# A change to a kernel

A Trainium2 kernel in raw Bass. Each change is traced through the code before it is run; then its result is given, and at the end why.

## The kernel

This version passes the check below. Lines that stand in the diff are not repeated here, as marked.

~~~python
from contextlib import ExitStack
import concourse.bass as bass
from concourse import mybir
F32 = mybir.dt.float32
BF16 = mybir.dt.bfloat16
U32 = mybir.dt.uint32
ALU = mybir.AluOpType
ACT = mybir.ActivationFunctionType
AX_X = mybir.AxisListType.X
PATCH = 16
TOPK = 2
# ... lines 12 to 31 stand in the diff
        def sem(name):
            return ctx.enter_context(nc.semaphore(name))
        def bc(ap, shape):
            return ap.to_broadcast(shape)
        xk = sb("xk", [P, HALVES, CH, HT])
        tokwb_sb = sb("tokwb_sb", [P, CH * D + 1])
# ... lines 38 to 76 stand in the diff
        e_sb = sb("e_sb", [TT, HALVES, NT, TT])
        ssum = sb("ssum", [TT, HALVES, NT])
        srec = sb("srec", [TT, HALVES, NT])
        vs = sb("vs", [TT, HALVES, NT, D])
        sq = sb("sq", [TT, HALVES, 3, NT, D])
        var = sb("var", [TT, HALVES, 3, NT])
        lnv = sb("lnv", [TT, HALVES, 3, NT])
        rstd = sb("rstd", [TT, HALVES, 3, NT])
# ... lines 85 to 100 stand in the diff
        fin = sb("fin", [TT, HALVES, NT, D])
# ... lines 102 to 133 stand in the diff
        sq_ready = [sem(f"sq_ready{k}") for k in range(3)]
        var_ready = [sem(f"var_ready{k}") for k in range(3)]
# ... lines 136 to 149 stand in the diff
        @block.sync
        def _(sp):
            sp.dma_start(tokwb_sb[:, :], tokw).then_inc(tokw_in, 16)
# ... lines 153 to 168 stand in the diff
                act.wait_ge(h_psum, h + 1)
                nc.scalar.activation(hT[:, h, :], p_h[h], ACT.Identity, bias=tok_b).then_inc(h_ready, 1)
            def exps(h):
                act.wait_ge(smax_ready, h + 1)
                for t in range(NT):
                    nc.scalar.activation(e_sb[:, h, t, :], p_s[h][:, t, :], ACT.Exp, bias=nsmax[:, h, t:t + 1],
                                         accum_out=ssum[:, h, t:t + 1]).then_inc(e_ready, 1)
            def squares(h, k, src):
                nc.scalar.activation(sq[:, h, k, :, :], src, ACT.Square, scale=D ** -0.5).then_inc(sq_ready[k], 1)
            def inverse_deviation(h, k):
                act.wait_ge(var_ready[k], h + 1)
                nc.scalar.activation(lnv[:, h, k, :], var[:, h, k, :], ACT.Ln, bias=eps_t[:, :]).then_inc(ln_ready[k], 1)
                act.wait_ge(ln_ready[k], h + 1)
# ... lines 182 to 213 stand in the diff
            nc.scalar.activation(a2[:, :, :], bc(p_a.unsqueeze(1), [P, 2, D]), ACT.Copy, scale=SCALE).then_inc(a_ready, 1)
            act.wait_ge(tokw_in, 16)
# ... lines 216 to 247 stand in the diff
                dve.wait_ge(t_psum, h + 1)
                nc.vector.tensor_copy(tT[:, h, :], p_t[h]).then_inc(t_ready, 1)
            def softmax_max(h):
                dve.wait_ge(s_psum, h + 1)
                nc.vector.tensor_reduce(nsmax[:, h, :], p_s[h], AX_X, ALU.max, negate=True).then_inc(smax_ready, 1)
            def values(h):
                dve.wait_ge(e_ready, NT * (h + 1))
                nc.vector.reciprocal(srec[:, h, :], ssum[:, h, :]).then_inc(srec_ready, 1)
                dve.wait_ge(srec_ready, h + 1)
                dve.wait_ge(v_psum, h + 1)
                nc.vector.tensor_tensor(vs[:, h, :, :], p_v[h], bc(srec[:, h, :].unsqueeze(2), [TT, NT, D]),
                                        ALU.mult).then_inc(vs_ready, 1)
            def variance(h, k):
                dve.wait_ge(sq_ready[k], h + 1)
                nc.vector.tensor_reduce(var[:, h, k, :], sq[:, h, k, :, :], AX_X, ALU.add).then_inc(var_ready[k], 1)
            def norm1_out(h):
                dve.wait_ge(rstd_ready[0], h + 1)
                shape = [TT, NT, 2, D]
                nc.vector.tensor_tensor(y1d[:, h, :, :, :], bc(p_y[h].unsqueeze(2), shape),
                                        bc(rstd[:, h, 0, :].unsqueeze(2).unsqueeze(3), shape),
# ... lines 268 to 288 stand in the diff
                nc.vector.tensor_tensor(hot[:, h, :, :, :], bc(iota_e[:, :].unsqueeze(1).unsqueeze(1), shape),
                                        bc(topi[:, h, :, 0:TOPK].unsqueeze(3), shape),
                                        ALU.is_equal).then_inc(hot_ready, 1)
                dve.wait_ge(gden_ready, h + 1)
                nc.vector.reciprocal(gw[:, h, :, 0], gden[:, h, :]).then_inc(gw0_ready, 1)
                dve.wait_ge(gw0_ready, h + 1)
                nc.vector.tensor_tensor(gw[:, h, :, 1], gw[:, h, :, 1], gw[:, h, :, 0], ALU.mult).then_inc(gw_ready, 1)
                dve.wait_ge(gw_ready, h + 1)
                dve.wait_ge(hot_ready, h + 1)
# ... lines 298 to 315 stand in the diff
            def norm3_out(h):
# ... lines 317 to 398 stand in the diff
            variance(1, 2)
            norm3_out(1)
        @block.tensor
        def _(pe):
            def embed(h, j):
                pe.wait_ge(x_in[h][j], 16)
                for c in range(*X_PARTS[j]):
                    half = slice(D * (c % 2), D * (c % 2 + 1))
                    mm = nc.tensor.matmul(p_h[h][half, :], tokw_sb[:, c, :], xk[:, h, c, :],
                                          start=(c < 2), stop=(c >= CH - 2))
                if j == len(X_PARTS) - 1:
                    mm.then_inc(h_psum, 1)
            def mask_scores(h):
                nc.tensor.matmul(p_s[h], ident[:, :], bc(mask[:, :].unsqueeze(1), [TT, NT, TT]),
                                 start=True, stop=False, skip_group_check=True)
            def project(h):
                pe.wait_ge(h_ready, h + 1)
                nc.tensor.matmul(p_t[h], a2[:, :, :].rearrange("p a d -> p (a d)"), hT[:, h, :],
                                 start=True, stop=True).then_inc(t_psum, 1)
            def scores(h):
                pe.wait_ge(t_ready, h + 1)
                for t in range(NT):
                    cols = slice(TT * t, TT * (t + 1))
                    mm = nc.tensor.matmul(p_s[h][:, t, :], hT[:, h, cols], tT[:, h, cols],
                                          start=False, stop=True, skip_group_check=True)
                mm.then_inc(s_psum, 1)
            def value_rows(h):
                for t in range(NT):
                    mm = nc.tensor.matmul(p_v[h][:, t, :], hT[:, h, TT * t:TT * (t + 1)], wv2[:, :],
                                          start=True, stop=True)
# ... lines 429 to 435 stand in the diff
                for t in range(NT):
                    mm = nc.tensor.matmul(p_y[h][:, t, :], e_sb[:, h, t, :], vs[:, h, t, :],
                                          start=False, stop=True, skip_group_check=True)
                mm.then_inc(y_psum, 1)
            def y1_transpose(h):
                pe.wait_ge(y1_ready, h + 1)
                for t in range(NT):
# ... lines 443 to 568 stand in the diff
    import concourse.bacc as bacc
    from concourse.bass_utils import run_bass_kernel_spmd
    a = {k: np.asarray(v) for k, v in inputs.items()}
    x = a["x"]
    B, C, H, W = x.shape
    nh, nw = H // PATCH, W // PATCH
    D, K = a["L0_tok_W"].shape
    E, _, F = a["L0_ffn_w1"].shape
# ... lines 577 to 593 stand in the diff
    args = [nc.dram_tensor(k, v.shape, mybir.dt.from_np(v.dtype), kind="ExternalInput").ap()
            for k, v in arrays.items()]
    out = nc.dram_tensor("out", (B, nh * nw, D), F32, kind="ExternalOutput").ap()
    vit_tower(nc, *args, out)
    r = run_bass_kernel_spmd(nc, [arrays], core_ids=[0])
    return r.results[0]["out"]
~~~

## The check

Each version is built for the chip and then run in the instruction-level simulator with its race detector on. The run must end, and the outputs must be finite and agree with the reference within bounds. A version can fail by a data race, a semaphore race, a deadlock, NaN or inf, wrong values, a read of memory that it has not written, or a refusal by the build. The simulator fills memory that was never written with NaN and refuses most reads of bytes that still belong to an earlier tile. The race detector takes semaphore waits and drains, with what follows from them, as order. Queue order serves between TensorE's matmuls and transposes, except in the row-tile case below; on another engine it does not order a compute instruction's write after an earlier compute instruction's read, whatever the distance. It also counts as data races, when nothing orders them, two engines on one PSUM bank and 32-partition quadrant, reads included; two matmuls from different row tiles of one tiling mode into one bank and quadrant; and two Pool instructions in which different Q7 cores both read or both write the same 16 partitions, the cores being counted from each operand's start partition. A wait on an engine's compute instruction covers its earlier compute instructions. Most reads of SBUF or PSUM bytes last written under another tensor's name are refused, padding included.

## Change 1, to the kernel above

~~~diff
--- before.py
+++ after.py
@@ -12,20 +12,22 @@
 EPS = 1e-5
 MASKED = -1.0e10
 OTHER_IMAGE = -1.0e30
-FAR = 4096.0
 TABLES = "natural_log_exp_and_others"
 WARM = 8
-def vit_tower(nc: bass.Bass, x_kt, tokw, small, w1, w2b1, out):
+def vit_tower(nc: bass.Bass, x_kt, tokw, small, w1x, w2, out):
     P, HALVES, CH, HT = x_kt.shape
     D = small.shape[0]
-    PAIRS, F = w1.shape[1], w1.shape[2]
-    E = 2 * PAIRS
+    F, E = w2.shape[0], w2.shape[1] // D
+    PAIRS = E // 2
     N = out.shape[1]
     TT = 2 * N
     NT = HT // TT
     SCALE = float(D) ** -0.5
-    RING = 2
+    RING, GB = 2, 2
+    WG = 2
+    PG = PAIRS // WG
     assert P == 2 * D == F and NT * TT == HT and out.shape[0] * N == HALVES * HT and CH % 2 == 0
+    assert w1x.shape[0] == D + 1 and PG * F == 512
     with ExitStack() as ctx:
         def sb(name, shape, dt=F32):
             return ctx.enter_context(nc.sbuf_tensor(name, shape, dt))
@@ -38,39 +40,28 @@
         tokw_sb = tokwb_sb[:, 0:CH * D].rearrange("p (c d) -> p c d", c=CH)
         tok_b = tokwb_sb[:, CH * D:CH * D + 1]
         small_sb = sb("small_sb", [D, small.shape[1]])
-        w1_sb = sb("w1_sb", [P, PAIRS, F])
-        w2b1_sb = sb("w2b1_sb", [F, E * D + E])
-        w2_sb = w2b1_sb[:, 0:E * D].rearrange("f (e d) -> f e d", e=E)
-        b1_sb = w2b1_sb[:, E * D:E * D + E]
-        wq, wk, wv = (small_sb[:, D * k:D * (k + 1)] for k in range(3))
-        o = 3 * D
-        b2 = small_sb[0:E, o:o + D]
-        o += D
-        gate_w = small_sb[:, o:o + E]
-        o += E
-        gamma, beta = (small_sb[:, o + k:o + k + 1] for k in range(2))
-        gate_b = small_sb[0:E, o + 2:o + 3]
-        steps = sb("steps", [1, P])
-        minus = sb("minus", [1, P])
-        minus2 = sb("minus2", [1, P])
-        ones = sb("ones", [1, P])
-        first = sb("first", [1, TT])
-        second = sb("second", [1, TT])
-        first_far = sb("first_far", [1, TT])
-        second_far = sb("second_far", [1, TT])
+        w1x_sb = sb("w1x_sb", [D + 1, E * F + E])
+        w1x_v = w1x_sb[:, 0:E * F].rearrange("k (r p f) -> k r p f", r=2, p=PAIRS)
+        gatex = w1x_sb[:, E * F:E * F + E]
+        w2_sb = sb("w2_sb", [F, E, D])
+        wq, wk, wv, b2 = (small_sb[:, D * k:D * (k + 1)] for k in range(4))
+        gamma, beta = (small_sb[:, 4 * D + k:4 * D + k + 1] for k in range(2))
         ident = sb("ident", [TT, TT])
-        cen2 = sb("cen2", [P, D])
+        cc2 = sb("cc2", [P, 2, D])
+        cen2, cgc2 = cc2[:, 0, :], cc2[:, 1, :]
+        cenb = sb("cenb", [D + 1, D])
         mask = sb("mask", [TT, TT])
-        other = sb("other", [TT, TT])
         iota_e = sb("iota_e", [TT, E])
         eps_t = sb("eps_t", [TT, 1])
+        one_t = sb("one_t", [P, 1])
         zeros = sb("zeros", [P, 512], BF16)
+        sel = sb("sel", [P, PAIRS // 2, 2, D])
         gcen = sb("gcen", [D, D])
         a2 = sb("a2", [P, 2, D])
         wv2 = sb("wv2", [P, D])
-        cgc2 = sb("cgc2", [P, D])
-        rows = sb("rows", [TT, D + E])
-        betac, gbias = rows[:, 0:D], rows[:, D:D + E]
+        betac = sb("betac", [TT, D])
+        gate_c = sb("gate_c", [D, E])
+        w1c = sb("w1c", [P, PAIRS, F])
         hT = sb("hT", [P, HALVES, HT])
         tT = sb("tT", [P, HALVES, HT])
         nsmax = sb("nsmax", [TT, HALVES, NT])
@@ -85,16 +76,15 @@
         y1d = sb("y1d", [TT, HALVES, NT, 2, D])
         yb = sb("yb", [TT, HALVES, NT, D])
         y1T = sb("y1T", [P, HALVES, HT])
-        lg = sb("lg", [TT, HALVES, NT, E])
         top = sb("top", [TT, HALVES, NT, 8])
         topi = sb("topi", [TT, HALVES, NT, 8], U32)
         gd = sb("gd", [TT, HALVES, NT])
         gw = sb("gw", [TT, HALVES, NT, TOPK])
         gden = sb("gden", [TT, HALVES, NT])
         hot = sb("hot", [TT, HALVES, NT, TOPK, E])
-        g = sb("g", [TT, HALVES, NT, E])
-        gT = sb("gT", [E, HALVES, HT])
-        gb = sb("gb", [P, HALVES, E, HT])
+        g = sb("g", [TT, HALVES, NT, 2, D])
+        gT = sb("gT", [P, HALVES, HT])
+        xg = sb("xg", [P, HALVES, PAIRS, HT])
         hid = sb("hid", [F, HALVES, E, HT])
         moe = sb("moe", [P, HALVES, HT])
         y3 = sb("y3", [TT, HALVES, NT, D])
@@ -102,32 +92,30 @@
         banks = ctx.enter_context(nc.psum_tensor("banks", [P, 8, 512], F32))
         def tiles(bank, width):
             return banks[0:TT, bank, 0:NT * width].rearrange("p (t d) -> p t d", t=NT)
+        p_a, p_wv, p_cgc, p_betac = banks[:, 5, 0:D], banks[:, 6, 0:D], banks[:, 7, 0:D], banks[0:TT, 7, D:2 * D]
         p_h = [banks[:, b, 0:HT] for b in (0, 4)]
         p_t = [banks[:, b, 0:HT] for b in (1, 5)]
         p_s = [tiles(b, TT) for b in (2, 6)]
         p_v = [tiles(b, D) for b in (3, 7)]
-        p_y = [tiles(b, D) for b in (0, 4)]
-        p_yT = [banks[:, b, 0:HT] for b in (1, 5)]
-        p_lg = [tiles(b, E) for b in (2, 6)]
-        p_gT = [banks[0:E, b, 0:HT] for b in (5, 7)]
+        p_gate = banks[0:D, 1, 0:E]
+        p_w1 = [banks[:, b, :] for b in (2, 3)]
+        p_y = [tiles(b, D) for b in (0, 7)]
+        p_yT = [banks[:, b, 0:HT] for b in (1, 7)]
+        p_lg = [tiles(b, E) for b in (2, 7)]
+        p_gT = [banks[:, b, 0:HT] for b in (4, 7)]
+        p_gb = [banks[:, b, 0:HT] for b in (5, 6)]
         p_hid = banks[:, 0:4, 0:HT]
-        p_moe = [banks[:, b, 0:HT] for b in (5, 6)]
-        p_c = [tiles(b, D) for b in (4, 5)]
-        p_cg = [tiles(b, D) for b in (7, 4)]
-        p_a, p_wv, p_cgc = banks[:, 5, 0:D], banks[:, 6, 0:D], banks[:, 7, 0:D]
-        p_rows = banks[0:TT, 7, D:2 * D + E]
-        p_apart, p_iota = banks[0:TT, 6, D:D + TT], banks[0:TT, 6, D + TT:D + TT + E]
-        p_apart2 = banks[:, 6, D + TT + E:2 * D + TT + E]
+        p_moe = [banks[:, b, 0:HT] for b in (4, 7)]
+        p_cc = [tiles(b, 2 * D) for b in (4, 5)]
         X_PARTS = tuple((c, c + 2) for c in range(0, CH, 2))
         x_in = [[sem(f"x_in{h}{c}") for c in range(len(X_PARTS))] for h in range(HALVES)]
         tokw_in, small_in, w1_in, w2_in = (sem(n) for n in ("tokw_in", "small_in", "w1_in", "w2_in"))
-        zeros_ready, eps_ready = sem("zeros_ready"), sem("eps_ready")
-        steps_ready, rows_ready, apart_psum, other_ready = (
-            sem(n) for n in ("steps_ready", "rows_ready", "apart_psum", "other_ready"))
-        cen_ready, ident_ready, iota_ready, below_ready, mask_ready, gcen_ready = (
-            sem(n) for n in ("cen_ready", "ident_ready", "iota_ready", "below_ready", "mask_ready", "gcen_ready"))
-        a_psum, wv_psum, late_psum = sem("a_psum"), sem("wv_psum"), sem("late_psum")
-        a_ready, wv_ready, late_ready = sem("a_ready"), sem("wv_ready"), sem("late_ready")
+        zeros_ready, filled, consts, cenb_ready, g_zero, sel_ready = (
+            sem(n) for n in ("zeros_ready", "filled", "consts", "cenb_ready", "g_zero", "sel_ready"))
+        gcen_ready, a_psum, wv_psum, cgc_psum = (sem(n) for n in ("gcen_ready", "a_psum", "wv_psum", "cgc_psum"))
+        a_ready, wv_ready, cgc_ready = sem("a_ready"), sem("wv_ready"), sem("cgc_ready")
+        gate_psum, gate_ready, w1_psum, w1_ready = (
+            sem(n) for n in ("gate_psum", "gate_ready", "w1_psum", "w1_ready"))
         h_psum, h_ready, t_psum, t_ready = sem("h_psum"), sem("h_ready"), sem("t_psum"), sem("t_ready")
         s_psum, smax_ready, e_ready, srec_ready = sem("s_psum"), sem("smax_ready"), sem("e_ready"), sem("srec_ready")
         v_psum, vs_ready, y_psum = sem("v_psum"), sem("vs_ready"), sem("y_psum")
@@ -136,14 +124,13 @@
         ln_ready = [sem(f"ln_ready{k}") for k in range(3)]
         rstd_ready = [sem(f"rstd_ready{k}") for k in range(3)]
         y1_ready, yb_ready, yT_psum, yT_ready = sem("y1_ready"), sem("yb_ready"), sem("yT_psum"), sem("yT_ready")
-        lg_psum, lg_ready, top_ready, topi_ready = sem("lg_psum"), sem("lg_ready"), sem("top_ready"), sem("topi_ready")
+        lg_psum, top_ready, topi_ready = sem("lg_psum"), sem("top_ready"), sem("topi_ready")
         gd_ready, ge_ready, gden_ready, gw0_ready, gw_ready = (
             sem(n) for n in ("gd_ready", "ge_ready", "gden_ready", "gw0_ready", "gw_ready"))
         hot_ready, hotw_ready, g_ready, gT_psum, gT_ready = (
             sem(n) for n in ("hot_ready", "hotw_ready", "g_ready", "gT_psum", "gT_ready"))
-        gb_in = [[sem(f"gb_in{h}_{e}") for e in range(E)] for h in range(HALVES)]
-        hid_psum, hid_relu, hid_ready = sem("hid_psum"), sem("hid_relu"), sem("hid_ready")
-        moe_psum, moe_ready, c_psum, cg_psum = sem("moe_psum"), sem("moe_ready"), sem("c_psum"), sem("cg_psum")
+        gb_psum, xg_ready, hid_psum, hid_ready = sem("gb_psum"), sem("xg_ready"), sem("hid_psum"), sem("hid_ready")
+        moe_psum, moe_ready, cc_psum = sem("moe_psum"), sem("moe_ready"), sem("cc_psum")
         y3_ready, fin_ready, out_done = sem("y3_ready"), sem("fin_ready"), sem("out_done")
         out_v = out.rearrange("b n d -> (b n) d").rearrange("(h t p) d -> h p t d", h=HALVES, t=NT)
         block = ctx.enter_context(nc.Block())
@@ -153,16 +140,48 @@
             for h in range(HALVES):
                 for j, (c0, c1) in enumerate(X_PARTS):
                     sp.dma_start(xk[:, h, c0:c1, :], x_kt[:, h, c0:c1, :]).then_inc(x_in[h][j], 16)
-            sp.dma_start(w1_sb[:, :, :], w1).then_inc(w1_in, 16)
-            sp.dma_start(w2b1_sb[:, :], w2b1).then_inc(w2_in, 16)
-            for h in range(HALVES):
-                sp.wait_ge(gT_ready, h + 1)
-                for e in range(E):
-                    sp.dma_start(gb[:, h, e, :], bc(gT[e:e + 1, h, :].unsqueeze(1), [1, P, HT])).then_inc(gb_in[h][e], 16)
+            sp.dma_start(w1x_sb[:, :], w1x).then_inc(w1_in, 16)
+            sp.dma_start(w2_sb[:, :, :].rearrange("f e d -> f (e d)"), w2).then_inc(w2_in, 16)
             for h in range(HALVES):
                 sp.wait_ge(fin_ready, h + 1)
                 sp.dma_start(out_v[h], fin[:, h, :, :]).then_inc(out_done, 16)
             sp.wait_ge(out_done, 16 * HALVES)
+        @block.gpsimd
+        def _(pool):
+            nc.gpsimd.memset(cen2, -1.0 / D).then_inc(filled, 1)
+            nc.gpsimd.memset(ident[:, :], 0.0).then_inc(filled, 1)
+            nc.gpsimd.memset(mask[:, :], 0.0).then_inc(filled, 1)
+            nc.gpsimd.memset(cenb[:, :], -1.0 / D).then_inc(filled, 1)
+            nc.gpsimd.memset(eps_t[:, :], EPS).then_inc(consts, 1)
+            nc.gpsimd.memset(one_t[:, :], 1.0).then_inc(consts, 1)
+            nc.gpsimd.iota(iota_e[:, :], pattern=[[1, E]], base=0, channel_multiplier=0,
+                           allow_small_or_imprecise_dtypes=True).then_inc(consts, 1)
+            pool.wait_ge(filled, 4)
+            nc.gpsimd.affine_select(out=cen2, in_=cen2, compare_op=ALU.not_equal, fill=1.0 - 1.0 / D,
+                                    base=0, pattern=[[-1, D]], channel_multiplier=1).then_inc(filled, 1)
+            nc.gpsimd.affine_select(out=mask[:, :], in_=mask[:, :], compare_op=ALU.is_gt, fill=MASKED * SCALE,
+                                    base=0, pattern=[[-1, TT]], channel_multiplier=1).then_inc(filled, 1)
+            nc.gpsimd.affine_select(out=ident[:, :], in_=ident[:, :], compare_op=ALU.not_equal, fill=1.0,
+                                    base=0, pattern=[[-1, TT]], channel_multiplier=1).then_inc(consts, 1)
+            pool.wait_ge(filled, 6)
+            nc.gpsimd.affine_select(out=cen2, in_=cen2, compare_op=ALU.not_equal, fill=1.0 - 1.0 / D,
+                                    base=-D, pattern=[[-1, D]], channel_multiplier=1).then_inc(consts, 1)
+            nc.gpsimd.affine_select(out=mask[:, 0:N], in_=mask[:, 0:N], compare_op=ALU.is_ge, fill=OTHER_IMAGE,
+                                    base=N - 1, pattern=[[0, N]], channel_multiplier=-1).then_inc(consts, 1)
+            nc.gpsimd.affine_select(out=mask[:, N:TT], in_=mask[:, N:TT], compare_op=ALU.is_ge, fill=OTHER_IMAGE,
+                                    base=-N, pattern=[[0, N]], channel_multiplier=1).then_inc(consts, 1)
+            nc.gpsimd.affine_select(out=cenb[:, :], in_=cenb[:, :], compare_op=ALU.not_equal, fill=1.0 - 1.0 / D,
+                                    base=0, pattern=[[-1, D]], channel_multiplier=1).then_inc(cenb_ready, 1)
+            pool.wait_ge(cenb_ready, 1)
+            nc.gpsimd.memset(cenb[D:D + 1, :], 1.0 / D).then_inc(cenb_ready, 1)
+            pool.wait_ge(cenb_ready, 2)
+            nc.gpsimd.memset(g[:, :, :, :, :], 0.0).then_inc(g_zero, 1)
+            nc.gpsimd.memset(sel[:, :, :, :], 0.0).then_inc(sel_ready, 1)
+            for r in range(2):
+                pool.wait_ge(sel_ready, r + 1)
+                nc.gpsimd.affine_select(out=sel[:, :, :, :], in_=sel[:, :, :, :], compare_op=ALU.not_equal, fill=1.0,
+                                        base=-(D + 2) * r, pattern=[[-4, PAIRS // 2], [-1, 2], [0, D]],
+                                        channel_multiplier=1).then_inc(sel_ready, 1)
         @block.scalar
         def _(act):
             def tokens(h):
@@ -182,32 +201,33 @@
                 nc.scalar.activation(rstd[:, h, k, :], lnv[:, h, k, :], ACT.Exp, scale=-0.5).then_inc(rstd_ready[k], 1)
             def yT_copy(h):
                 act.wait_ge(yT_psum, h + 1)
-                nc.scalar.copy(y1T[:, h, :], p_yT[h]).then_inc(yT_ready, 1)
+                nc.scalar.activation(y1T[:, h, :], p_yT[h], ACT.Identity, bias=one_t[:, :]).then_inc(yT_ready, 1)
+            def w1_copy(k):
+                act.wait_ge(w1_psum, k + 1)
+                nc.scalar.copy(w1c[:, PG * k:PG * (k + 1), :].rearrange("p a f -> p (a f)"), p_w1[k]).then_inc(w1_ready, 1)
             def gate_exp(h):
                 act.wait_ge(gd_ready, h + 1)
                 nc.scalar.activation(gw[:, h, :, 1], gd[:, h, :], ACT.Exp).then_inc(ge_ready, 1)
             def gT_copy(h):
                 act.wait_ge(gT_psum, h + 1)
                 nc.scalar.copy(gT[:, h, :], p_gT[h]).then_inc(gT_ready, 1)
-            def relu(h, e):
-                act.wait_ge(hid_psum, h * PAIRS + e // 2 + 1)
-                nc.scalar.activation(hid[:, h, e, :], p_hid[:, e % 4, :], ACT.Relu,
-                                     bias=b1_sb[:, e:e + 1]).then_inc(hid_relu, 1)
+            def relu(h, p):
+                act.wait_ge(hid_psum, h * PAIRS + p + 1)
+                slot = 2 * (p % RING)
+                nc.scalar.activation(hid[:, h, 2 * p:2 * p + 2, :], p_hid[:, slot:slot + 2, :],
+                                     ACT.Relu).then_inc(hid_ready, 1)
             def moe_copy(h):
                 act.wait_ge(moe_psum, h + 1)
                 nc.scalar.copy(moe[D:P, h, :], p_moe[h][D:P, :]).then_inc(moe_ready, 1)
-            def norm1(h):
+            def squares1(h):
                 act.wait_ge(y_psum, h + 1)
                 squares(h, 0, p_y[h])
-                inverse_deviation(h, 0)
-            def norm2(h):
-                act.wait_ge(c_psum, h + 1)
-                squares(h, 1, p_c[h])
-                inverse_deviation(h, 1)
-            def norm3(h):
+            def squares2(h):
+                act.wait_ge(cc_psum, h + 1)
+                squares(h, 1, p_cc[h][:, :, 0:D])
+            def squares3(h):
                 act.wait_ge(y3_ready, h + 1)
                 squares(h, 2, y3[:, h, :, :])
-                inverse_deviation(h, 2)
             act.dma_start(small_sb[:, :], small).then_inc(small_in, 16)
             nc.scalar.preload_act_table_set(TABLES)
             act.wait_ge(a_psum, 1)
@@ -216,32 +236,46 @@
             tokens(0)
             exps(0)
             tokens(1)
-            act.wait_ge(eps_ready, 1)
-            norm1(0)
+            act.wait_ge(consts, 7)
+            squares1(0)
+            inverse_deviation(0, 0)
+            w1_copy(0)
             yT_copy(0)
             exps(1)
             gate_exp(0)
-            act.wait_ge(w2_in, 16)
+            w1_copy(1)
+            gT_copy(0)
             relu(0, 0)
             relu(0, 1)
+            squares1(1)
             relu(0, 2)
-            gT_copy(0)
-            norm1(1)
             relu(0, 3)
+            inverse_deviation(1, 0)
+            relu(0, 4)
             yT_copy(1)
-            for e in range(4, E):
-                relu(0, e)
-                if e == 8:
-                    gate_exp(1)
+            relu(0, 5)
+            gate_exp(1)
+            relu(0, 6)
+            relu(0, 7)
             gT_copy(1)
-            for e in range(E):
-                relu(1, e)
+            relu(1, 0)
             moe_copy(0)
-            norm2(0)
-            norm3(0)
+            relu(1, 1)
+            relu(1, 2)
+            relu(1, 3)
+            squares2(0)
+            relu(1, 4)
+            inverse_deviation(0, 1)
+            relu(1, 5)
+            relu(1, 6)
+            squares3(0)
+            relu(1, 7)
+            inverse_deviation(0, 2)
             moe_copy(1)
-            norm2(1)
-            norm3(1)
+            squares2(1)
+            inverse_deviation(1, 1)
+            squares3(1)
+            inverse_deviation(1, 2)
         @block.vector
         def _(dve):
             def t_copy(h):
@@ -268,21 +302,17 @@
                                         ALU.mult).then_inc(y1_ready, 1)
             def y1_beta(h):
                 dve.wait_ge(y1_ready, h + 1)
-                nc.vector.tensor_tensor(yb[:, h, :, :], y1d[:, h, :, 0, :], bc(betac.unsqueeze(1), [TT, NT, D]),
+                nc.vector.tensor_tensor(yb[:, h, :, :], y1d[:, h, :, 0, :], bc(betac[:, :].unsqueeze(1), [TT, NT, D]),
                                         ALU.add).then_inc(yb_ready, 1)
-            def gates_top(h):
+            def gates(h):
+                shape = [TT, NT, TOPK, E]
                 dve.wait_ge(lg_psum, h + 1)
-                nc.vector.tensor_tensor(lg[:, h, :, :], p_lg[h], bc(gbias.unsqueeze(1), [TT, NT, E]),
-                                        ALU.add).then_inc(lg_ready, 1)
-                dve.wait_ge(lg_ready, h + 1)
-                for t in range(NT):
-                    nc.vector.max(top[:, h, t, :], lg[:, h, t, :]).then_inc(top_ready, 1)
+                for t in range(NT):
+                    nc.vector.max(top[:, h, t, :], p_lg[h][:, t, :]).then_inc(top_ready, 1)
                 dve.wait_ge(top_ready, NT * (h + 1))
                 nc.vector.tensor_tensor(gd[:, h, :], top[:, h, :, 1], top[:, h, :, 0], ALU.subtract).then_inc(gd_ready, 1)
                 for t in range(NT):
-                    nc.vector.max_index(topi[:, h, t, :], top[:, h, t, :], lg[:, h, t, :]).then_inc(topi_ready, 1)
-            def gates_out(h):
-                shape = [TT, NT, TOPK, E]
+                    nc.vector.max_index(topi[:, h, t, :], top[:, h, t, :], p_lg[h][:, t, :]).then_inc(topi_ready, 1)
                 dve.wait_ge(ge_ready, h + 1)
                 nc.vector.tensor_scalar(gden[:, h, :], gw[:, h, :, 1], 1.0, None, ALU.add).then_inc(gden_ready, 1)
                 dve.wait_ge(topi_ready, NT * (h + 1))
@@ -298,18 +328,21 @@
                 nc.vector.tensor_tensor(hot[:, h, :, :, :], hot[:, h, :, :, :],
                                         bc(gw[:, h, :, :].unsqueeze(3), shape), ALU.mult).then_inc(hotw_ready, 1)
                 dve.wait_ge(hotw_ready, h + 1)
-                nc.vector.tensor_tensor(g[:, h, :, :], hot[:, h, :, 0, :], hot[:, h, :, 1, :],
-                                        ALU.add).then_inc(g_ready, 1)
-            def gate_hidden(h, e):
-                dve.wait_ge(hid_relu, h * E + e + 1)
-                dve.wait_ge(gb_in[h][e], 16)
-                nc.vector.tensor_tensor(hid[:, h, e, :], hid[:, h, e, :], gb[:, h, e, :], ALU.mult).then_inc(hid_ready, 1)
+                dve.wait_ge(g_zero, 1)
+                twice = [TT, NT, 2, E]
+                nc.vector.tensor_tensor(g[:, h, :, :, 0:E], bc(hot[:, h, :, 0, :].unsqueeze(2), twice),
+                                        bc(hot[:, h, :, 1, :].unsqueeze(2), twice), ALU.add).then_inc(g_ready, 1)
+            def gate_tokens(h, p):
+                dve.wait_ge(gb_psum, h * PAIRS + p + 1)
+                nc.vector.tensor_tensor(xg[:, h, p, :], p_gb[p % GB], y1T[:, h, :], ALU.mult).then_inc(xg_ready, 1)
+            def moe_add(h):
+                dve.wait_ge(moe_psum, h + 1)
+                nc.vector.tensor_tensor(moe[0:D, h, :], p_moe[h][0:D, :], y1T[0:D, h, :], ALU.add).then_inc(moe_ready, 1)
             def norm2_out(h):
                 dve.wait_ge(rstd_ready[1], h + 1)
-                dve.wait_ge(cg_psum, h + 1)
                 dve.wait_ge(yb_ready, h + 1)
                 for t in range(NT):
-                    ins = nc.vector.scalar_tensor_tensor(out=y3[:, h, t, :], in0=p_cg[h][:, t, :],
+                    ins = nc.vector.scalar_tensor_tensor(out=y3[:, h, t, :], in0=p_cc[h][:, t, D:2 * D],
                                                          scalar=rstd[:, h, 1, t:t + 1], in1=yb[:, h, t, :],
                                                          op0=ALU.mult, op1=ALU.add)
                 ins.then_inc(y3_ready, 1)
@@ -317,82 +350,51 @@
                 dve.wait_ge(rstd_ready[2], h + 1)
                 nc.vector.tensor_tensor(fin[:, h, :, :], y3[:, h, :, :],
                                         bc(rstd[:, h, 2, :].unsqueeze(2), [TT, NT, D]), ALU.mult).then_inc(fin_ready, 1)
-            def moe_add(h):
-                dve.wait_ge(moe_psum, h + 1)
-                nc.vector.tensor_tensor(moe[0:D, h, :], p_moe[h][0:D, :], y1T[0:D, h, :], ALU.add).then_inc(moe_ready, 1)
             nc.vector.memset(zeros[:, :], 0.0).then_inc(zeros_ready, 1)
-            nc.vector.memset(steps[:, 0:1], 0.0).then_inc(steps_ready, 1)
-            nc.vector.memset(ones[:, :], 1.0).then_inc(rows_ready, 1)
-            nc.vector.memset(first[:, 0:N], 1.0).then_inc(rows_ready, 1)
-            nc.vector.memset(first[:, N:TT], 0.0).then_inc(rows_ready, 1)
-            nc.vector.memset(second[:, 0:N], 0.0).then_inc(rows_ready, 1)
-            nc.vector.memset(second[:, N:TT], 1.0).then_inc(rows_ready, 1)
-            nc.vector.memset(first_far[:, 0:N], FAR).then_inc(rows_ready, 1)
-            nc.vector.memset(first_far[:, N:TT], 0.0).then_inc(rows_ready, 1)
-            nc.vector.memset(second_far[:, 0:N], 0.0).then_inc(rows_ready, 1)
-            nc.vector.memset(second_far[:, N:TT], FAR).then_inc(rows_ready, 1)
-            nc.vector.memset(eps_t[:, :], EPS).then_inc(eps_ready, 1)
-            for k in range(7):
-                n = 1 << k
-                dve.wait_ge(steps_ready, k + 1)
-                nc.vector.tensor_scalar(steps[:, n:2 * n], steps[:, 0:n], float(n), None, ALU.add).then_inc(steps_ready, 1)
-            dve.wait_ge(steps_ready, 8)
-            nc.vector.tensor_scalar(minus[:, :], steps[:, :], -1.0, None, ALU.mult).then_inc(rows_ready, 1)
-            nc.vector.tensor_scalar(minus2[:, :].rearrange("o (a d) -> o a d", a=2),
-                                    bc(steps[:, 0:D].unsqueeze(1), [1, 2, D]), -1.0, None,
-                                    ALU.mult).then_inc(rows_ready, 1)
-            dve.wait_ge(apart_psum, 1)
-            nc.vector.tensor_scalar(cen2[:, :], p_apart2, 0.0, -1.0 / D, ALU.is_equal, ALU.add).then_inc(cen_ready, 1)
-            nc.vector.tensor_scalar(ident[:, :], p_apart, 0.0, None, ALU.is_equal).then_inc(ident_ready, 1)
-            nc.vector.tensor_scalar(other[:, :], p_apart, FAR / 2, OTHER_IMAGE, ALU.is_ge, ALU.mult).then_inc(other_ready, 1)
-            nc.vector.tensor_scalar(mask[:, :], p_apart, 0.0, MASKED * SCALE, ALU.is_ge, ALU.mult).then_inc(below_ready, 1)
-            nc.vector.tensor_copy(iota_e[:, :], p_iota).then_inc(iota_ready, 1)
-            dve.wait_ge(other_ready, 1)
-            dve.wait_ge(below_ready, 1)
-            nc.vector.tensor_tensor(mask[:, :], mask[:, :], other[:, :], ALU.add).then_inc(mask_ready, 1)
             dve.wait_ge(small_in, 16)
-            dve.wait_ge(cen_ready, 1)
+            dve.wait_ge(consts, 7)
             nc.vector.tensor_scalar(gcen[:, :], cen2[0:D, :], gamma, None, ALU.mult).then_inc(gcen_ready, 1)
             dve.wait_ge(wv_psum, 1)
             nc.vector.tensor_copy(wv2[:, :], p_wv).then_inc(wv_ready, 1)
+            dve.wait_ge(cgc_psum, 1)
+            nc.vector.tensor_copy(cgc2, p_cgc).then_inc(cgc_ready, 1)
+            nc.vector.tensor_copy(betac[:, :], p_betac).then_inc(cgc_ready, 1)
             t_copy(0)
             softmax_max(0)
             values(0)
-            dve.wait_ge(late_psum, 1)
-            nc.vector.tensor_copy(cgc2[:, :], p_cgc).then_inc(late_ready, 1)
-            nc.vector.tensor_copy(rows[:, :], p_rows).then_inc(late_ready, 1)
+            variance(0, 0)
             t_copy(1)
-            variance(0, 0)
+            dve.wait_ge(gate_psum, 1)
+            nc.vector.tensor_copy(gate_c[:, :], p_gate).then_inc(gate_ready, 1)
+            norm1_out(0)
             softmax_max(1)
-            norm1_out(0)
-            dve.wait_ge(iota_ready, 1)
-            dve.wait_ge(late_ready, 2)
-            gates_top(0)
-            gates_out(0)
+            gates(0)
+            gate_tokens(0, 0)
+            gate_tokens(0, 1)
             values(1)
+            gate_tokens(0, 2)
+            gate_tokens(0, 3)
             variance(1, 0)
+            gate_tokens(0, 4)
+            gate_tokens(0, 5)
             norm1_out(1)
+            gate_tokens(0, 6)
+            gate_tokens(0, 7)
+            dve.wait_ge(cgc_ready, 2)
             y1_beta(0)
-            for e in range(2):
-                gate_hidden(0, e)
-            gates_top(1)
-            gate_hidden(0, 2)
-            gates_out(1)
-            for e in range(3, E):
-                gate_hidden(0, e)
+            gates(1)
+            for p in range(4):
+                gate_tokens(1, p)
+            moe_add(0)
+            gate_tokens(1, 4)
+            gate_tokens(1, 5)
+            variance(0, 1)
+            gate_tokens(1, 6)
+            gate_tokens(1, 7)
+            norm2_out(0)
             y1_beta(1)
-            for e in range(E):
-                gate_hidden(1, e)
-                if e == 3:
-                    moe_add(0)
-                if e == 5:
-                    variance(0, 1)
-                if e == 7:
-                    norm2_out(0)
-                if e == 9:
-                    variance(0, 2)
-                if e == 11:
-                    norm3_out(0)
+            variance(0, 2)
+            norm3_out(0)
             moe_add(1)
             variance(1, 1)
             norm2_out(1)
@@ -429,7 +431,7 @@
                 mm.then_inc(v_psum, 1)
             def residual(h):
                 for t in range(NT):
-                    nc.tensor.matmul(p_y[h][:, t, :], hT[:, h, TT * t:TT * (t + 1)], cen2[:, :],
+                    nc.tensor.matmul(p_y[h][:, t, :], hT[:, h, TT * t:TT * (t + 1)], cen2,
                                      start=(t == 0), stop=False, skip_group_check=True)
             def attend(h):
                 pe.wait_ge(vs_ready, h + 1)
@@ -443,126 +445,172 @@
                     mm = nc.tensor.transpose(p_yT[h][:, TT * t:TT * (t + 1)],
                                              y1d[:, h, t, :, :].rearrange("p a d -> p (a d)"), ident[:, :])
                 mm.then_inc(yT_psum, 1)
+            def w1_centre(k):
+                for r in range(2):
+                    mm = nc.tensor.matmul(p_w1[k][D * r:D * (r + 1), :], cenb[:, :],
+                                          w1x_v[:, r, PG * k:PG * (k + 1), :].rearrange("k p f -> k (p f)"),
+                                          start=True, stop=True)
+                mm.then_inc(w1_psum, 1)
             def logits(h):
                 pe.wait_ge(yT_ready, h + 1)
                 for t in range(NT):
-                    mm = nc.tensor.matmul(p_lg[h][:, t, :], y1T[0:D, h, TT * t:TT * (t + 1)], gate_w, start=True, stop=True)
+                    mm = nc.tensor.matmul(p_lg[h][:, t, :], y1T[0:D, h, TT * t:TT * (t + 1)], gate_c[:, :],
+                                          start=True, stop=True)
                 mm.then_inc(lg_psum, 1)
             def gates_transpose(h):
                 pe.wait_ge(g_ready, h + 1)
                 for t in range(NT):
-                    mm = nc.tensor.transpose(p_gT[h][:, TT * t:TT * (t + 1)], g[:, h, t, :], ident[:, :])
+                    mm = nc.tensor.transpose(p_gT[h][:, TT * t:TT * (t + 1)],
+                                             g[:, h, t, :, :].rearrange("p r k -> p (r k)"), ident[:, :])
                 mm.then_inc(gT_psum, 1)
+            def gates_spread(h, j):
+                i = h * PAIRS + 2 * j
+                pe.wait_ge(gT_ready, h + 1)
+                if i:
+                    pe.wait_ge(xg_ready, i)
+                for r in range(2):
+                    rows = slice(D * r, D * (r + 1))
+                    nc.tensor.matmul(p_gb[r], sel[rows, j, :, :].rearrange("k a d -> k (a d)"), gT[rows, h, :],
+                                     start=True, stop=True).then_inc(gb_psum, 1)
+            def gates_spread_first(p):
+                pe.wait_ge(g_ready, 1)
+                for t in range(NT):
+                    for r in range(2):
+                        e = 2 * p + r
+                        mm = nc.tensor.matmul(p_gb[p][D * r:D * (r + 1), TT * t:TT * (t + 1)],
+                                              bc(g[:, 0, t, 0, e:e + 1], [TT, D]), ident[:, :], start=True, stop=True)
+                mm.then_inc(gb_psum, 1)
             def experts_in(h, p):
                 i = h * PAIRS + p
+                pe.wait_ge(xg_ready, i + 1)
                 if i >= RING:
-                    pe.wait_ge(hid_relu, 2 * (i - RING + 1))
+                    pe.wait_ge(hid_ready, i - RING + 1)
                 for r in range(2):
                     rows = slice(D * r, D * (r + 1))
-                    mm = nc.tensor.matmul(p_hid[:, (2 * p + r) % 4, :], w1_sb[rows, p, :], y1T[rows, h, :],
+                    mm = nc.tensor.matmul(p_hid[:, 2 * (p % RING) + r, :], w1c[rows, p, :], xg[rows, h, p, :],
                                           start=True, stop=True)
                 mm.then_inc(hid_psum, 1)
             def experts_out(h, p):
-                pe.wait_ge(hid_ready, h * E + 2 * p + 2)
+                pe.wait_ge(hid_ready, h * PAIRS + p + 1)
                 for r in range(2):
                     e = 2 * p + r
                     mm = nc.tensor.matmul(p_moe[h][D * r:D * (r + 1), :], w2_sb[:, e, :], hid[:, h, e, :],
-                                          start=(p == 0 and r == 1), stop=(p == PAIRS - 1))
+                                          start=(p == 0), stop=(p == PAIRS - 1))
                 if p == PAIRS - 1:
                     mm.then_inc(moe_psum, 1)
             def experts_bias(h):
                 pe.wait_ge(gT_ready, h + 1)
-                nc.tensor.matmul(p_moe[h][0:D, :], b2, gT[:, h, :], start=True, stop=False)
+                nc.tensor.matmul(p_moe[h][0:D, :], b2, gT[0:D, h, :], start=False, stop=False)
             def combine(h):
                 pe.wait_ge(moe_ready, 2 * (h + 1))
-                for dst, cen, done in ((p_c[h], cen2, c_psum), (p_cg[h], cgc2, cg_psum)):
-                    for t in range(NT):
-                        mm = nc.tensor.matmul(dst[:, t, :], moe[:, h, TT * t:TT * (t + 1)], cen[:, :],
-                                              start=True, stop=True)
-                    mm.then_inc(done, 1)
+                for t in range(NT):
+                    mm = nc.tensor.matmul(p_cc[h][:, t, :], moe[:, h, TT * t:TT * (t + 1)],
+                                          cc2[:, :, :].rearrange("p a d -> p (a d)"), start=True, stop=True)
+                mm.then_inc(cc_psum, 1)
             def keep_warm(n, bank):
                 for _ in range(n):
                     nc.tensor.matmul(banks[:, bank, :], zeros[:, 0:P], zeros[:, :], start=True, stop=True)
             pe.wait_ge(zeros_ready, 1)
-            keep_warm(8, 4)
+            keep_warm(WARM, 4)
+            pe.wait_ge(consts, 7)
             pe.wait_ge(small_in, 16)
             for r in range(2):
                 mm = nc.tensor.matmul(p_a[D * r:D * (r + 1), :], wq, wk, start=True, stop=True)
             mm.then_inc(a_psum, 1)
-            pe.wait_ge(tokw_in, 16)
-            embed(0, 0)
-            embed(0, 1)
-            pe.wait_ge(steps_ready, 8)
-            pe.wait_ge(rows_ready, 11)
-            for k, (rows, cols) in enumerate(((ones, steps), (minus, ones), (first, second_far), (second, first_far))):
-                nc.tensor.matmul(p_apart, rows[:, 0:TT], cols[:, 0:TT], start=(k == 0), stop=(k == 3))
-            nc.tensor.matmul(p_iota, ones[:, 0:TT], steps[:, 0:E], start=True, stop=True)
-            nc.tensor.matmul(p_apart2, ones[:, :], steps[:, 0:D], start=True, stop=False)
-            nc.tensor.matmul(p_apart2, minus2[:, :], ones[:, 0:D], start=False, stop=True).then_inc(apart_psum, 1)
-            embed(0, 2)
-            keep_warm(1, 3)
-            pe.wait_ge(cen_ready, 1)
-            pe.wait_ge(mask_ready, 1)
             for r in range(2):
                 mm = nc.tensor.matmul(p_wv[D * r:D * (r + 1), :], wv, cen2[0:D, :], start=True, stop=True)
             mm.then_inc(wv_psum, 1)
+            pe.wait_ge(tokw_in, 16)
+            embed(0, 0)
+            pe.wait_ge(gcen_ready, 1)
+            for r in range(2):
+                nc.tensor.matmul(p_cgc[D * r:D * (r + 1), :], cen2[0:D, :], gcen[:, :], start=True, stop=True)
+            nc.tensor.matmul(p_betac, bc(beta, [D, TT]), cen2[0:D, :], start=True, stop=True).then_inc(cgc_psum, 1)
+            embed(0, 1)
+            embed(0, 2)
+            mask_scores(0)
             pe.wait_ge(a_ready, 1)
             project(0)
-            mask_scores(0)
             pe.wait_ge(wv_ready, 1)
             value_rows(0)
             scores(0)
             residual(0)
             embed(1, 0)
-            pe.wait_ge(gcen_ready, 1)
-            for r in range(2):
-                nc.tensor.matmul(p_cgc[D * r:D * (r + 1), :], cen2[0:D, :], gcen[:, :], start=True, stop=True)
-            nc.tensor.matmul(p_rows[:, 0:D], bc(beta, [D, TT]), cen2[0:D, :], start=True, stop=True)
-            nc.tensor.matmul(p_rows[:, D:D + E], bc(gate_b, [E, TT]), ident[0:E, 0:E], start=True,
-                             stop=True).then_inc(late_psum, 1)
             embed(1, 1)
             embed(1, 2)
             mask_scores(1)
             attend(0)
             project(1)
-            pe.wait_ge(late_ready, 2)
+            pe.wait_ge(w1_in, 16)
+            pe.wait_ge(cenb_ready, 2)
+            nc.tensor.matmul(p_gate, cenb[:, :], gatex, start=True, stop=True).then_inc(gate_psum, 1)
+            pe.wait_ge(cgc_ready, 2)
             value_rows(1)
             scores(1)
+            w1_centre(0)
+            pe.wait_ge(gate_ready, 1)
+            y1_transpose(0)
+            keep_warm(2, 0)
+            pe.wait_ge(w1_ready, 1)
+            logits(0)
+            w1_centre(1)
+            keep_warm(8, 0)
+            gates_spread_first(0)
+            pe.wait_ge(e_ready, 2 * NT)
+            gates_transpose(0)
+            gates_spread_first(1)
+            pe.wait_ge(w1_ready, 2)
+            experts_in(0, 0)
+            experts_in(0, 1)
+            pe.wait_ge(vs_ready, 2)
             residual(1)
-            keep_warm(2, 1)
-            y1_transpose(0)
-            keep_warm(2, 5)
-            logits(0)
-            pe.wait_ge(w1_in, 16)
-            experts_in(0, 0)
-            pe.wait_ge(lg_ready, 1)
-            experts_in(0, 1)
-            keep_warm(6, 5)
-            gates_transpose(0)
+            attend(1)
+            pe.wait_ge(sel_ready, 3)
+            gates_spread(0, 1)
+            pe.wait_ge(w2_in, 16)
+            pe.wait_ge(gT_ready, 1)
+            experts_out(0, 0)
             experts_in(0, 2)
-            attend(1)
             experts_in(0, 3)
-            pe.wait_ge(gT_ready, 1)
-            keep_warm(2, 5)
+            gates_spread(0, 2)
+            experts_out(0, 1)
+            experts_out(0, 2)
+            experts_in(0, 4)
+            experts_in(0, 5)
             y1_transpose(1)
-            experts_in(0, 4)
+            gates_spread(0, 3)
+            experts_bias(0)
+            experts_out(0, 3)
+            experts_out(0, 4)
             logits(1)
-            for p in range(5, PAIRS):
-                experts_in(0, p)
-            pe.wait_ge(w2_in, 16)
-            experts_bias(0)
-            experts_out(0, 0)
+            experts_in(0, 6)
+            experts_in(0, 7)
             gates_transpose(1)
-            for p in range(PAIRS):
-                experts_in(1, p)
-                if p + 1 < PAIRS:
-                    experts_out(0, p + 1)
+            experts_out(0, 5)
+            experts_out(0, 6)
+            gates_spread(1, 0)
+            experts_out(0, 7)
+            experts_in(1, 0)
+            experts_in(1, 1)
+            gates_spread(1, 1)
+            experts_out(1, 0)
+            experts_in(1, 2)
+            experts_in(1, 3)
+            gates_spread(1, 2)
+            combine(0)
+            experts_out(1, 1)
+            experts_out(1, 2)
+            experts_in(1, 4)
+            experts_in(1, 5)
+            gates_spread(1, 3)
             experts_bias(1)
-            experts_out(1, 0)
-            combine(0)
-            for p in range(1, PAIRS):
-                experts_out(1, p)
-            pe.wait_ge(sq_ready[1], 1)
+            experts_out(1, 3)
+            experts_out(1, 4)
+            experts_in(1, 6)
+            experts_in(1, 7)
+            experts_out(1, 5)
+            experts_out(1, 6)
+            experts_out(1, 7)
             combine(1)
 def kernel(**inputs):
     import numpy as np
@@ -577,17 +625,19 @@
     tokens = B * nh * nw
     ch = K // 128
     xt = x.reshape(B, C, nh, PATCH, nw, PATCH).transpose(1, 3, 5, 0, 2, 4).reshape(ch, 128, 2, tokens // 2)
-    gate_b = np.pad(a["L0_ffn_gate_b"], (0, D - E))
     b2 = np.pad(a["L0_ffn_b2"], ((0, D - E), (0, 0)))
+    w1 = a["L0_ffn_w1"].reshape(E // 2, 2, D, F).transpose(2, 1, 0, 3).reshape(D, E * F)
+    b1 = a["L0_ffn_b1"].reshape(E // 2, 2, F).transpose(1, 0, 2).reshape(1, E * F)
     tokw = a["L0_tok_W"].T.reshape(ch, 128, D).transpose(1, 0, 2).reshape(128, ch * D)
     tok_b = np.pad(a["L0_tok_b"], (0, 128 - D))
     arrays = {
         "x_kt": xt.transpose(1, 2, 0, 3),
         "tokw": np.concatenate([tokw, tok_b[:, None]], axis=1),
-        "small": np.concatenate([a["L0_attn_Wq"], a["L0_attn_Wk"], a["L0_attn_Wv"], b2, a["L0_ffn_gate_w"],
-                                 a["L0_ffn_gamma"][:, None], a["L0_ffn_beta"][:, None], gate_b[:, None]], axis=1),
-        "w1": a["L0_ffn_w1"].reshape(E // 2, 2, D, F).transpose(1, 2, 0, 3).reshape(2 * D, E // 2, F),
-        "w2b1": np.concatenate([a["L0_ffn_w2"].transpose(1, 0, 2).reshape(F, E * D), a["L0_ffn_b1"].T], axis=1),
+        "small": np.concatenate([a["L0_attn_Wq"], a["L0_attn_Wk"], a["L0_attn_Wv"], b2,
+                                 a["L0_ffn_gamma"][:, None], a["L0_ffn_beta"][:, None]], axis=1),
+        "w1x": np.concatenate([np.concatenate([w1, b1], axis=0),
+                               np.concatenate([a["L0_ffn_gate_w"], a["L0_ffn_gate_b"][None]], axis=0)], axis=1),
+        "w2": a["L0_ffn_w2"].transpose(1, 0, 2).reshape(F, E * D),
     }
     arrays = {k: np.ascontiguousarray(v) for k, v in arrays.items()}
     nc = bacc.Bacc("TRN2", target_bir_lowering=False, num_devices=1)
~~~

### Trace

1. Hunk list.
- Signature: `w1x, w2` replace `w1, w2b1`; adds `GB`, `WG`, `PG`; asserts `PG * F == 512`.
- SBUF: drops the row-building tiles, `lg` and `gb`; adds `w1x_sb`, `w2_sb`, `cc2`, `cenb`, `one_t`, `sel`, `gate_c`, `w1c`, `xg`; `g` and `gT` widen.
- PSUM: new map for `p_y`, `p_yT`, `p_lg`, `p_gT`, `p_gb`, `p_moe`, `p_cc`, `p_w1`, `p_gate`.
- Semaphores: `filled`, `consts`, `cenb_ready`, `g_zero`, `sel_ready`, `cgc_ready`, `gate_*`, `w1_*`, `gb_psum`, `xg_ready`.
- SP: the gate broadcast DMAs go. Pool: a new block. ACT, DVE and PE: new helpers and order.
- Host: weights repacked.

2. Packing. D=64, P=F=128, and PG*F=512 gives PG=4, PAIRS=8, E=16. `w1.reshape(E//2,2,D,F).transpose(2,1,0,3)` gives k,r,p,f, which matches `"k (r p f) -> k r p f"`; b1 is laid out alike. `small` is four D blocks, then gamma at 4D and beta at 4D+1, as sliced. The dict order matches the argument order.

3. Do the Pool constants order correctly? `filled` reaches 4 from four memsets before `wait_ge(filled, 4)`. The two selects make 6, and the next-stage selects follow `wait_ge(filled, 6)`. `consts`: eps, one, iota =3, ident 4, cen2 5, mask halves 6 and 7. Every waiter asks 7, the total. `cenb[D:D+1]` starts at partition 64, so core 0 writes bytes core 4 wrote; `pool.wait_ge(cenb_ready, 1)` orders that.

4. Constant values. `cen2`: p-j=0, then p-64-j=0, filled with 1-1/D over -1/D. The mask keeps p-j>0, so j>=p gets MASKED, as in the old `p_apart >= 0` with apart=j-p. Columns 0:N keep p<=N-1 and columns N:TT keep p>=N; the others get -1e30. The old sum differs only below fp32 rounding at that size.

5. `sel`: r=0 fills p=4j+a, r=1 fills p=66+4j+a. `gates_spread(h,j)` with r=0 gives partition a*64+d the gate 4j+a, pair 2j; r=1 gives gate 4j+2+a, pair 2j+1. For j=3, r=1: rows 78 and 79, experts 14 and 15. `gT` rows 64..79 repeat the gates, since `g[..., 0:E]` is written for both r. The remaining columns are zero from Pool, covered by `dve.wait_ge(g_zero, 1)`. `pe.wait_ge(sel_ready, 3)` covers memset plus both selects.

6. Is adding 1 to `y1T` harmless? `cenb` gives W - colmean + b/D. The norm1 output sums to zero over D, so (x+1)·Wc = xW + b. The same holds for `gate_c`. In the residual, `moe = p_moe + y1T` carries the 1, but both `cen2` and `cgc2` annihilate a constant. `y1_beta` reads `y1d`, without the 1. Gates are positive, so relu(g·z)=g·relu(z). b2 is added once, from `gT[0:D]`.

7. Bank reuse, early.
- Bank 0: `residual(0)` follows `h_ready` 1; `keep_warm(2,0)` follows `y1_ready` 1, hence both `p_y[0]` readers.
- Bank 1: `p_gate` follows `t_ready` 1; the transpose follows `gate_ready` 1.
- Bank 2: `w1_centre(0)` follows `attend(0)`, whose `vs_ready` 1 implies the exps. `logits(0)` follows `w1_ready` 1.
- Bank 3: `w1_centre(1)` follows `vs_ready` 1, which covers the read of `p_v[0]`.
- Bank 4: `gates_transpose(0)` follows `h_ready` 2.
- Bank 5: `project(1)` follows `a_ready`; `gates_spread_first(0)` follows `t_ready` 2.
- Bank 6: `mask_scores(1)` follows `wv_ready`; `gates_spread_first(1)` follows `pe.wait_ge(e_ready, 2 * NT)`.
- Bank 7: `value_rows(1)` follows `cgc_ready` 2; `residual(1)` follows `vs_ready` 2.

8. Bank reuse, late. `experts_in(0,0)` takes banks 0,1 after `yT_ready` 1. `experts_in(0,1)` takes banks 2,3 after `g_ready` 1 (the `max_index` reads are done, since DVE waited `topi_ready`) and `w1_ready` 2. Bank 4 for `p_moe[0]` follows `gT_ready` 1; `combine(0)` follows `moe_ready` 2. Bank 7 runs y, yT, lg, gT, moe, gated by `y1_ready`, `yT_ready`, `g_ready` and `gT_ready` at 2. `combine(1)` in bank 5 follows xg 16. `moe_copy` and `moe_add` share a bank but use partitions 64:128 and 0:64, different quadrants.

9. Could row tiles collide? In `experts_in`, r=0 and r=1 write banks 2s and 2s+1; `gates_spread` writes 5 and 6. Each of those banks keeps one row tile for later repeats. `w1_centre` has K=65, beyond a 64-row tile. `experts_bias` joins K=128 matmuls, another mode.

10. Accumulation bits. `experts_out` has `start=(p == 0)` for both halves, on separate quadrants, and `experts_bias` runs after p=0 in both halves with `start=False`. In `gates_spread_first`, repeated starts in a bank clear bits, not data, and nothing accumulates there. The Trainium skill's PSUM page says just that.

11. Ring counts. `gb_psum`: first spreads give 1,2; spread(0,1) waits xg 2 and gives 3,4; spread(1,0) waits 8 and gives 9,10; spread(1,3) waits 14 and gives 15,16. `gate_tokens(1,7)` waits 16. `experts_in` i=2 waits `hid_ready` 1, i=15 waits 14. DVE reads `y1T` without `yT_ready`, but every `gb_psum` it awaits comes after PE's `logits(h)` wait.

12. Can the queues lock? PE `scores(1)` needs `t_copy(1)`, behind `variance(0,0)`, which needs `squares1(0)`, which needs `attend(0)`: earlier on PE. ACT `w1_copy(0)` needs `w1_centre(0)`, after `scores(1)`: open. `gate_exp(0)` needs DVE `gates(0)`, which needs `logits(0)`, which needs `yT_copy(0)`, earlier on ACT. `y1_transpose(1)` needs `inverse_deviation(1,0)` after relu(0,3), issued. `gate_exp(1)` sits before relu(0,6); it needs `logits(1)`, preceding `experts_in(0,6)`. `combine(0)` needs `moe_add(0)` after `gate_tokens(1,3)`, whose spread precedes it. `squares3(0)` before relu(1,7) needs `norm2_out(0)`, behind `gate_tokens(1,7)`, whose spread(1,3) waits only xg 14. Nothing circles.

13. `moe_ready` has two incrementers. `moe_copy(1)` and `moe_add(1)` need `moe_psum` 2, issued after `combine(0)` passed its wait, so value 2 has one meaning.

14. Operand rules. `max` and `max_index` take one PSUM input; width 16 is enough. `w1_centre` writes exactly 512 columns. `p_cc` needs NT*2D<=512; NT is not printed, though the other tiles suggest it is small. Pool never touches PSUM. `iota` into fp32 carries its flag. All `consts` tiles are written before reading, and `moe` in both halves.

15. Weighing. No fault found. The riskiest access is the early bank 6 write by `gates_spread_first(1)`, closed by `pe.wait_ge(e_ready, 2 * NT)`. The remaining doubt is the unprinted NT and top-2 sensitivity to rounding. A pass is the forecast.

Verdict before the run: it passes the check (chance of passing: 84 in 100).

### Result

The version passed the check. It also gave the right result on a Trainium2 chip.

## Why change 1 passed

A near version failed with a data race:

~~~text
RaceCondition: Serialization hazard (Pool instruction with Q7 core 0 writing SBUF partitions 64-79 then Pool instruction with Q7 core 4 writing SBUF partitions 64-79): the earlier instruction is Pool instruction #20 and engine Pool is only synchronized with Pool instructions through #19 when the current instruction issues; two Q7 cores both reading, or both writing, the same 16 SBUF partitions at the same time can corrupt data and hang the Pool engine (seen on trn2 hardware). Make the Pool engine wait for the earlier instruction's completion before it issues the current one.
Earlier instruction:
[cut]
~~~

From that version to this one:

~~~diff
--- before.py
+++ after.py
@@ -175,4 +175,5 @@
             pool.wait_ge(cenb_ready, 1)
             nc.gpsimd.memset(cenb[D:D + 1, :], 1.0 / D).then_inc(cenb_ready, 1)
+            pool.wait_ge(cenb_ready, 2)
             nc.gpsimd.memset(g[:, :, :, :, :], 0.0).then_inc(g_zero, 1)
             nc.gpsimd.memset(sel[:, :, :, :], 0.0).then_inc(sel_ready, 1)
@@ -557,6 +558,6 @@
             gates_spread_first(0)
             pe.wait_ge(e_ready, 2 * NT)
+            gates_transpose(0)
             gates_spread_first(1)
-            gates_transpose(0)
             pe.wait_ge(w1_ready, 2)
             experts_in(0, 0)
@@ -585,13 +586,12 @@
             experts_in(0, 6)
             experts_in(0, 7)
+            gates_transpose(1)
             experts_out(0, 5)
             experts_out(0, 6)
             gates_spread(1, 0)
-            gates_transpose(1)
             experts_out(0, 7)
             experts_in(1, 0)
             experts_in(1, 1)
             gates_spread(1, 1)
-            pe.wait_ge(gT_ready, 2)
             experts_out(1, 0)
             experts_in(1, 2)
~~~

The easiest place to break is the Pool row write `nc.gpsimd.memset(cenb[D:D + 1, :], 1.0 / D)`. With D = 64 it starts at partition 64, and a Pool instruction's cores are counted from its operand's start partition, so Q7 core 0 writes there. Every other Pool operand starts at partition 0, so core 4 serves partitions 64-79.

Both sides are held. Before the row write, `pool.wait_ge(cenb_ready, 1)` covers the `affine_select` over `cenb`. After it, `pool.wait_ge(cenb_ready, 2)` covers the row write before `memset(g...)` and `memset(sel...)`. Different buffers do not help, because the hazard is two cores on the same 16 partitions.

The near version lacked that second wait. The other lines that differ are in the TensorE order (the places of `gates_transpose` and one `gT_ready` wait) and touch no Pool instruction. Its message has core 0 writing partitions 64-79, then core 4 writing them, with Pool synchronized only through #19 while the earlier one is #20. It does not print the pair. The earlier must be the `cenb` row write, the only Pool write starting at 64 and so the only one in which core 0 writes partitions 64-79. The later is `memset(g...)` if TT exceeds 64, otherwise `memset(sel...)`. The deciding rule is the message's. The skill's GPSIMD page adds that consecutive Pool instructions are no barrier between cores.

The trace in hindsight. The forecast was right, but the trace closed only half of the deciding risk. Step 3 saw that core 0 writes bytes core 4 wrote and closed the side before the row write with `cenb_ready` 1. It never quoted `pool.wait_ge(cenb_ready, 2)` or asked about the next Pool writes, where the near version fails. Step 15 ranks as "riskiest access" the bank 6 write, a PSUM access; the near run points to the Pool row write instead. The recounted `consts` 7, `filled` 6, spread waits 2, 8, 14 and ring wait 14 hold. Step 14 rested on unprinted NT: 128·NT must not exceed 512, so NT at most 4. The pass settles that and the rounding doubt for these inputs.

To carry over. When a change adds a Pool write starting at a nonzero partition, count the Q7 cores from that start and check for a completion wait both before it and before the next Pool instruction reaching the same 16 partitions, even in another buffer.
